# Quantised cross-attention and a top-2 mixture-of-experts block with tanh gates

A Trainium2 kernel in raw Bass, and a series of changes to it. Each change is traced through the code, then its result is given.

The kernel takes 16 tiles of 128 tokens through three stages: normalisation with projection and quantisation of queries, keys and values; attention over 16 heads; and a routed feed-forward block with eight experts and one shared expert. The sync engine issues the loads and stores, the tensor engine does the matmuls and transposes into PSUM, the scalar and vector engines read PSUM, and the Pool engine splits keys and computes normalisation factors. Each engine runs its own program, and named semaphores, raised by one per step and by 16 per DMA, order producers, consumers and buffer reuse. Many dependencies inside one engine are counted by `Chain`, whose `step` waits for the instruction it has just issued while `inc` only counts it. In the feed-forward stage, each tile's 2112 features are made in six chunks of 352 columns of `h_rows`, transposed in five groups through `M`, and summed by `down` into `OB[:, 0:C]`.

## The inputs

The reference program's inputs, by name, type and shape:

~~~text
x: float32 [32, 64, 256]
ctx_2048: float32 [32, 64, 256]
g_xattn: float32 [1]
g_ffn: float32 [1]
L0_xattn_Wq: float32 [256, 256]
L0_xattn_bq: float32 [256]
L0_xattn_Wkv: float32 [256, 512]
L0_xattn_bkv: float32 [512]
L0_xattn_Wp: float32 [256, 256]
L0_xattn_bp: float32 [256]
L0_ffn_router_weight: float32 [8, 256]
L0_ffn_gate_up_proj: float32 [8, 352, 256]
L0_ffn_down_proj: float32 [8, 256, 176]
L0_ffn_sh_gate_w: float32 [704, 256]
L0_ffn_sh_up_w: float32 [704, 256]
L0_ffn_sh_down_w: float32 [256, 704]
L0_ffn_shared_gate_w: float32 [1, 256]
~~~

## The kernel

This version passes the check below. Parts that the changes do not touch are left out, as marked.

~~~python
import concourse.bass as bass
from concourse import mybir
from contextlib import ExitStack
import math
F32 = mybir.dt.float32
BF16 = mybir.dt.bfloat16
F16 = mybir.dt.float16
U16 = mybir.dt.uint16
U8 = mybir.dt.uint8
U32 = mybir.dt.uint32
ALU = mybir.AluOpType
ACT = mybir.ActivationFunctionType
AX = mybir.AxisListType
P = 128
TOKENS = 2048
TILES = TOKENS // P
C = 256
CH = C // P
HEADS = 16
HD = C // HEADS
PAIRS = HEADS // 2
HALF = TOKENS // 2
KT = TOKENS // P
KTH = KT // 2
QUARTERS = TOKENS // 512
XPARTS = 4
UNITS = TILES * HEADS
EXPERTS = 8
I_MOE = 176
I_SH = 704
FEATS = EXPERTS * I_MOE + I_SH
CHUNK = 2 * I_MOE
CHUNKS = FEATS // CHUNK
BLOCKS = -(-FEATS // P)
LAST_BLOCK = FEATS - (BLOCKS - 1) * P
GROUPS = [(g, min(g + 4, BLOCKS)) for g in range(0, BLOCKS, 4)]
ROUND = 1.5 * 2.0 ** 23
MARK = 0x6400
MARKS = 2.0 ** 73 * (1 + MARK / 2.0 ** 23)
LN_EPS = 1e-5
Q_SCALE = 1.0 / math.sqrt(HD)
LN255 = math.log(255.0)
DVE_A, POOL_A = 6, 4
DVE_FRONT = 12
def build(nc, x, ctx_in, g_xattn, g_ffn, w_q, b_q, w_kv, b_kv, b_v_cols, w_p, b_p, w_route, w_gate, w_up, w_down, out):
    stack = ExitStack()
    with stack:
        def sb(name, shape, dt):
            return stack.enter_context(nc.sbuf_tensor(name, shape, dt))
        def pb(name, shape, dt=F32):
            return stack.enter_context(nc.psum_tensor(name, shape, dt))
        def sem(name):
            return stack.enter_context(nc.semaphore(name))
# ... lines 54 to 80 left out
        def carver(area):
            at = [0]
            def carve(n):
                at[0] += n
                return area[:, at[0] - n:at[0]]
            return carve
# ... lines 87 to 109 left out
        E = [sb(f"E{i}", [P, TOKENS], U16) for i in range(2)]
        PT = [sb(f"PT{i}", [P, HALF], BF16) for i in range(4)]
# ... lines 112 to 141 left out
        X = [pb(f"X{i}", [P, HALF]) for i in range(2)]
        M = [pb(f"M{i}", [P, 512]) for i in range(2)]
        TB = pb("TB", [P, 512])
        OB = pb("OB", [P, 512])
# ... lines 146 to 216 left out
        N_W = 6
        N_WL = 5
        N_FFW = 5
        N_PAD = 5
        def wait(eng, s, n):
            if isinstance(n, int) and n <= 0:
                return
            eng.wait_ge(s, n)
        def hold(eng):
            eng.sem_inc(s_held, 1)
        def after(t, s, k):
            return (t, s + k) if s + k < HEADS else (t + 1, s + k - HEADS)
        class Chain:
            def __init__(self, eng, s):
                self.eng, self.s, self.base, self.k = eng, s, 0, 0
            def at(self, base):
                self.base, self.k = base, 0
            def inc(self, ins):
                self.k += 1
                ins.then_inc(self.s, 1)
            def step(self, ins, held=False):
                self.inc(ins)
                self.eng.wait_ge(self.s, self.base + self.k)
                if held:
                    hold(self.eng)
        block = stack.enter_context(nc.Block())
        @block.sync
        def _(sp):
            def load(dst, src, done):
                sp.dma_start(dst, src).then_inc(done, 16)
            def tile_in(n, u):
                wait(sp, s_xt, n - 1)
                sp.dma_start(ctx_tile[u], ctx_in[n]).then_inc(s_ctx[u], 16)
            def load_x(i):
                part = slice(i * TILES // XPARTS, (i + 1) * TILES // XPARTS)
                sp.dma_start(x_all[:, part, :], x[part].rearrange("t p c -> p t c")).then_inc(s_x[i], 16)
            load_x(0)
            tile_in(0, 0)
            load(w_qk[:, :, 0:C], w_q.rearrange("(m p) n -> p m n", p=P), s_w)
            load(b_qk[:, 0:C], b_q.partition_broadcast(P), s_w)
            load_x(1)
            load(w_qk[:, :, C:2 * C], w_kv.rearrange("(m p) n -> p m n", p=P)[:, :, 0:C], s_w)
            load(w_v[:, :, :], w_kv.rearrange("(m p) n -> p m n", p=P)[:, :, C:2 * C], s_w)
            load(b_qk[:, C:2 * C], b_kv[0:C].partition_broadcast(P), s_w)
            load(b_v[:, :], b_v_cols, s_w)
            tile_in(1, 1)
            load_x(2)
            load_x(3)
            load(gates[:, 0:1], g_xattn.partition_broadcast(P), s_wl)
            load(gates[:, 1:2], g_ffn.partition_broadcast(P), s_wl)
            load(b_o[:, :], b_p.partition_broadcast(P), s_wl)
            load(w_o[:, :, :], w_p.rearrange("(m p) n -> p m n", p=P), s_wl)
            load(w_r[:, :, :], w_route.rearrange("(m p) n -> p m n", p=P), s_wl)
            sp.wait_ge(s_pad, N_PAD)
            for e in range(2):
                rows = slice(64 * (1 - e), 64 * (1 - e) + 64)
                for a in range(2):
                    sp.dma_start(q_cols[rows, e:HEADS:2, 1024 * a:1024 * (a + 1)],
                                 PT[0][rows, :].unsqueeze(1).broadcast_to([64, HEADS // 2, 1024])
                                 ).then_inc(s_zero, 16)
            with sp.Fori(1, TILES // 2) as i:
                for u in range(2):
                    tile_in(2 * i + u, u)
            sp.wait_ge(s_vra, 2)
            sp.wait_ge(s_vrd, 2)
            for m in range(CH):
                sp.dma_start(gu_w[:, m, 0, :], w_gate[m]).then_inc(s_ffw, 16)
                sp.dma_start(gu_w[:, m, 1, :], w_up[m]).then_inc(s_ffw, 16)
            sp.wait_ge(s_xs, 2 * HEADS * TILES)
            sp.dma_start(d_w[:, :, :], w_down.rearrange("(b p) n -> p b n", p=P)).then_inc(s_ffw, 16)
            with sp.Fori(0, TILES) as n:
                sp.wait_ge(s_fi, n + 1)
                sp.dma_start(out[n], x_all[:, n, :]).then_inc(s_out, 16)
            sp.wait_ge(s_out, 16 * TILES)
        @block.gpsimd
        def _(pool):
            chain = Chain(pool, s_pool)
            for ident in (id_f, id_h, id_b):
                chain.step(pool.memset(ident[:, :], 0.0))
                pool.affine_select(out=ident[:, :], in_=ident[:, :], compare_op=ALU.not_equal, fill=1.0, base=0,
                                   pattern=[[-1, P]], channel_multiplier=1).then_inc(s_id, 1)
            pool.memset(expo[:, :], -0.5).then_inc(s_id, 1)
            pool.iota(lanes[:, :], pattern=[[1, EXPERTS]], base=0, channel_multiplier=0,
                      allow_small_or_imprecise_dtypes=True).then_inc(s_id, 1)
            for u in range(2):
                pool.memset(q_pad[u], 0.0).then_inc(s_pad, 1)
            for u in range(2):
                pool.memset(k_pad[u], 0.0).then_inc(s_pad, 1)
            pool.memset(PT[0][:, :], 0.0).then_inc(s_pad, 1)
            pool.wait_ge(s_pad, N_PAD)
            pool.wait_ge(s_id, 5)
            for i in range(XPARTS):
                part = slice(i * TILES // XPARTS, (i + 1) * TILES // XPARTS)
                pool.wait_ge(s_stat, i + 1)
                chain.step(pool.tensor_scalar(vpe[:, part], mv[:, part, 1], LN_EPS, None, ALU.add))
                pool.tensor_tensor(rstd[:, part, 0], vpe[:, part], expo[:, part], ALU.pow).then_inc(s_rstd, 1)
            hat = k_hat.rearrange("p (h d) -> p h d", h=HEADS)
            rest = k_rest.rearrange("p (h d) -> p h d", h=HEADS)
            def split_k(n, u):
                chain.at(3 + XPARTS + POOL_A * n)
                pool.wait_ge(s_ki, n + 1)
                chain.step(pool.tensor_tensor(
                    hat, k_int[u].rearrange("p (h d) -> p h d", h=HEADS),
                    s_all[:, n, HEADS:2 * HEADS].unsqueeze(2).broadcast_to([P, HEADS, HD]), ALU.mult))
                wait(pool, s_kt, n - 1)
                hold(pool)
                chain.step(pool.tensor_copy(k_pad[u][:, :, 0, :], hat))
                chain.step(pool.tensor_tensor(rest, hat, k_pad[u][:, :, 0, :], ALU.subtract), held=True)
                chain.step(pool.tensor_copy(k_pad[u][:, :, 1, :], rest))
                pool.tensor_tensor(k_pad[u][:, :, 2, :], rest, k_pad[u][:, :, 1, :], ALU.subtract).then_inc(s_kp, 1)
                assert chain.k == POOL_A
            split_k(0, 0)
            split_k(1, 1)
            with pool.Fori(1, TILES // 2) as i:
                for u in range(2):
                    split_k(2 * i + u, u)
            end_a = 3 + XPARTS + POOL_A * TILES
            def front(n):
                wait(pool, s_x1, n)
                pool.tensor_tensor(x_bias, x_all[:, n, :], b_o[:, :], ALU.add).then_inc(s_xb, 1)
                pool.wait_ge(s_st2, n + 1)
                hold(pool)
                chain.at(end_a + n)
                chain.step(pool.tensor_scalar(vpe2, mv2[:, 1:2], LN_EPS, None, ALU.add))
                pool.tensor_tensor(rstd2, vpe2, expo[:, 0:1], ALU.pow).then_inc(s_rs2, 1)
            pool.wait_ge(s_wp, 4)
            pool.wait_ge(s_xs, 2 * HEADS * TILES)
            front(0)
            with pool.Fori(1, TILES) as n:
                front(n)
        @block.scalar
        def _(act):
            def copy_turned(n, u):
                act.wait_ge(s_xt, n + 1)
                wait(act, s_qkv, n - 1)
                act.activation(turned[u], X[0][:, 512 * u:512 * u + 512], ACT.Copy).then_inc(s_tc, 1)
            def store_v(n, u):
                act.wait_ge(s_qkv, n + 1)
                for m in range(CH):
                    last = act.activation(v_ch[:, m, bass.ts(n, P)], M[u][:, bass.ts(m, P)],
                                          ACT.Identity, bias=b_v[:, m:m + 1])
                last.then_inc(s_vev, 1)
            def store_q(n):
                act.wait_ge(s_qt, n + 1)
                for e in range(2):
                    rows = slice(64 * e, 64 * e + 64)
                    last = act.activation(q_cols[rows, e:HEADS:2, bass.ts(n, P)],
                                          TB[:, :].bitcast(BF16)[rows, :].rearrange("p (j n) -> p j n", j=PAIRS),
                                          ACT.Copy)
                last.then_inc(s_qe, 1)
            def stage_a(n, u, more=True):
                if more:
                    copy_turned(n + 1, 1 - u)
                store_v(n, u)
                if not isinstance(n, int) or n >= 2:
                    store_q(n - 2)
            copy_turned(0, 0)
            act.wait_ge(s_w, 16 * N_W)
            stage_a(0, 0)
            act.wait_ge(s_wl, 16 * N_WL)
            act.activation(tgates[:, :], gates[:, :], ACT.Tanh).then_inc(s_tg, 1)
            stage_a(1, 1)
            with act.Fori(1, TILES // 2 - 1) as i:
                for u in range(2):
                    stage_a(2 * i + u, u)
            stage_a(TILES - 2, 0)
            stage_a(TILES - 1, 1, False)
            store_q(TILES - 2)
            store_q(TILES - 1)
            def exp_half(t, s, half):
                U = HEADS * t + s
                j = 2 * s + half
                act.wait_ge(s_xs, 2 * U + half + 1)
                if half == 0:
                    act.wait_ge(s_bi, U + 1)
                    wait(act, s_tu, 2 * U - 2)
                act.activation(E[s % 2][:, :].bitcast(U8)[:, 2 * HALF * half:2 * HALF * (half + 1):2], X[half][:, :],
                               ACT.Exp, bias=bias[:, s % 4:s % 4 + 1], scale=s_all[:, t, s:s + 1],
                               accum_out=acc_all[:, t, j:j + 1]).then_inc(s_ex, 1)
            def store_second(t, s):
                U = HEADS * t + s
                act.wait_ge(s_tu, 2 * U + 2)
                wait(act, s_pv, 2 * U - 2)
                act.activation(PT[2 + s % 2][:, :], TB16, ACT.Copy, bias=-1024.0).then_inc(s_eb, 1)
            def attend(t, last):
                for s in range(HEADS):
                    exp_half(t, s, 1)
                    if s + 1 < HEADS or not last:
                        exp_half(*after(t, s, 1), 0)
                    store_second(t, s)
            def store_v_rows(i):
                k = 2 * i
                act.wait_ge(s_vt, k + 1)
                act.activation(v_rows[:, 4 * k:4 * k + 4, :].rearrange("p a c -> p (a c)"),
                               TB[:, :].bitcast(BF16), ACT.Copy).then_inc(s_vra, 1)
            act.wait_ge(s_mark, 2)
            store_v_rows(0)
# ... lines 414 to 419 left out
            def copy_att(n):
                act.wait_ge(s_at, n + 1)
                act.activation(att_t, TB[:, 0:C], ACT.Copy).then_inc(s_ac, 1)
            def copy_xn2(n):
                act.wait_ge(s_x2t, n + 1)
                wait(act, s_gu, CHUNKS * n)
                act.activation(xn2_t, TB[:, C:2 * C], ACT.Copy).then_inc(s_x2c, 1)
            def route(n):
                act.wait_ge(s_gap, n + 1)
                act.activation(e_gap, gap, ACT.Exp)
                act.activation(th_sh, logits[:, EXPERTS:EXPERTS + 1], ACT.Tanh, scale=0.5).then_inc(s_eg, 1)
            def tanh_chunk(n, c):
                act.wait_ge(s_gu, CHUNKS * n + c + 1)
                wait(act, s_ga, CHUNKS * n + c - 1)
                act.activation(th[c % 2], X[0][:, 512 * (c % 2):512 * (c % 2) + CHUNK], ACT.Tanh,
                               scale=0.5).then_inc(s_th, 1)
            def copy_h(n, g):
                a, b = GROUPS[g]
                rows = LAST_BLOCK if b - a == 1 else P
                act.wait_ge(s_ht, len(GROUPS) * n + g + 1)
                wait(act, s_dn, n)
                act.activation(h_cols[0:rows, a:b, :],
                               M[g % 2][0:rows, 0:P * (b - a)].rearrange(
                                   "p (b n) -> p b n", b=b - a), ACT.Copy).then_inc(s_hc, 1)
            def ffn(n, front):
                tanh_chunk(n, 0)
                tanh_chunk(n, 1)
                if front:
                    copy_att(n + 1)
                tanh_chunk(n, 2)
                copy_h(n, 0)
                tanh_chunk(n, 3)
                copy_h(n, 1)
                tanh_chunk(n, 4)
                tanh_chunk(n, 5)
                copy_h(n, 2)
                if front:
                    copy_xn2(n + 1)
                copy_h(n, 3)
                copy_h(n, 4)
                if front:
                    route(n + 1)
            copy_att(0)
            copy_xn2(0)
            route(0)
            ffn(0, True)
            with act.Fori(1, TILES - 1) as n:
                ffn(n, True)
            ffn(TILES - 1, False)
        @block.vector
        def _(dve):
            chain = Chain(dve, s_dve)
            for i in range(2):
                dve.memset(E[i][:, :].bitcast(F32), MARKS).then_inc(s_mark, 1)
            def statistics(i):
                tiles = range(i * TILES // XPARTS, (i + 1) * TILES // XPARTS)
                dve.wait_ge(s_x[i], 16)
                for n in tiles:
                    chain.inc(dve.bn_stats(stats[:, n, :], x_all[:, n, :]))
                dve.wait_ge(s_dve, chain.k)
                for n in tiles:
                    last = dve.bn_aggr(mv[:, n, :], stats[:, n, :])
                last.then_inc(s_stat, 1)
            def normalise(n, u, part=XPARTS - 1):
                dve.wait_ge(s_rstd, part + 1)
                wait(dve, s_xt, n - 1)
                dve.tensor_scalar(xn[u], x_all[:, n, :], mv[:, n, 0:1], rstd[:, n, :], ALU.subtract,
                                  ALU.mult).then_inc(s_xn, 1)
            def quantise(n, u):
                wait(dve, s_qp, n)
                dve.wait_ge(s_qkv, n + 1)
                dve.tensor_tensor(qk, X[1][:, 512 * u:512 * u + 512], b_qk[:, :], ALU.add).then_inc(s_qkb, 1)
                dve.wait_ge(s_qkb, n + 1)
                heads = qk.rearrange("p (h d) -> p h d", h=2 * HEADS)
                chain.step(dve.tensor_reduce(amax, heads, axis=AX.X, op=ALU.max,
                                             apply_absolute_value=True))
                chain.step(dve.tensor_scalar(s_all[:, n, :], amax, 1.0 / 127.0, 1e-8, ALU.mult, ALU.max))
                chain.inc(dve.tensor_scalar(nsq_all[:, n, :], s_all[:, n, 0:HEADS], -1.0, None, ALU.mult))
                chain.step(dve.reciprocal(r_step, s_all[:, n, :]))
                chain.step(dve.tensor_tensor(heads, heads, r_step.unsqueeze(2).broadcast_to(
                    [P, 2 * HEADS, HD]), ALU.mult))
                wait(dve, s_kp, n - 1)
                dve.tensor_scalar(k_int[u], qk[:, C:2 * C], ROUND, -ROUND, ALU.add, ALU.add).then_inc(s_ki, 1)
                wait(dve, s_qt, n - 1)
                dve.tensor_scalar(
                    q_pad[u][:, :, 0:3, :],
                    qk[:, 0:C].rearrange("p (h d) -> p h d", h=HEADS).unsqueeze(2).broadcast_to([P, HEADS, 3, HD]),
                    ROUND, -ROUND, ALU.add, ALU.add).then_inc(s_qp, 1)
            def store_k(n):
                dve.wait_ge(s_kt, n + 1)
                dve.tensor_copy(k_cols[:, :, bass.ts(n, P)], OB[:, :].bitcast(BF16).rearrange(
                    "p (j n) -> p j n", j=PAIRS)).then_inc(s_ke, 1)
            def v_maxima(n):
                dve.wait_ge(s_vev, n + 1)
                chain.inc(dve.tensor_reduce(v_amax_t[:, n, :], v_ch[:, :, bass.ts(n, P)], axis=AX.X, op=ALU.max,
                                            apply_absolute_value=True))
            def stage_a(n, u, more=True):
                chain.at(BASE_A + DVE_A * n)
                if more:
                    normalise(n + 2, u)
                quantise(n, u)
                v_maxima(n)
                assert chain.k == DVE_A
                if not isinstance(n, int) or n >= 2:
                    store_k(n - 2)
            statistics(0)
            dve.wait_ge(s_w, 16 * N_W)
            dve.tensor_scalar(w_qk[:, :, 0:C], w_qk[:, :, 0:C], Q_SCALE, None, ALU.mult).then_inc(s_wp, 1)
            chain.step(dve.tensor_scalar(b_qk[:, 0:C], b_qk[:, 0:C], Q_SCALE, None, ALU.mult))
            dve.wait_ge(s_stat, 1)
            normalise(0, 0, 0)
            normalise(1, 1, 0)
            for i in range(1, XPARTS):
                statistics(i)
            dve.wait_ge(s_stat, XPARTS)
            BASE_A = chain.k
            stage_a(0, 0)
            stage_a(1, 1)
            with dve.Fori(1, TILES // 2 - 1) as i:
                for u in range(2):
                    stage_a(2 * i + u, u)
            stage_a(TILES - 2, 0, False)
            stage_a(TILES - 1, 1, False)
            chain.at(BASE_A + DVE_A * TILES)
            dve.wait_ge(s_dve, chain.base)
            chain.step(dve.tensor_reduce(v_amax[:, :], v_amax_t.rearrange("p t m -> p m t"), axis=AX.X, op=ALU.max))
            chain.step(dve.tensor_scalar(v_step[:, :], v_amax[:, :], 1.0 / 127.0, 1e-8, ALU.mult, ALU.max))
            chain.step(dve.reciprocal(v_rstep[:, :], v_step[:, :]))
            for m in range(CH):
                chain.inc(dve.tensor_scalar(v_ch[:, m, :], v_ch[:, m, :], v_rstep[:, m:m + 1], ROUND, ALU.mult,
                                            ALU.add))
                store_k(TILES - CH + m)
                dve.wait_ge(s_dve, chain.base + chain.k)
                dve.tensor_scalar(v_ints[:, m, :], v_ch[:, m, :], -ROUND, None, ALU.add).then_inc(s_vi, 1)
            def store_v(i):
                k = 2 * i + 1
                dve.wait_ge(s_vt, k + 1)
                dve.tensor_copy(v_rows[:, 4 * k:4 * k + 4, :].rearrange("p a c -> p (a c)"),
                                OB[:, :].bitcast(BF16)).then_inc(s_vrd, 1)
            def reduce_quarter(t, s, k):
                U = HEADS * t + s
                dve.wait_ge(s_ms, QUARTERS * U + k + 1)
                dve.tensor_reduce(mx[:, s % 4, k:k + 1], M[k % 2][:, :], axis=AX.X, op=ALU.max).then_inc(s_mr, 1)
            def row_max(t, s):
                U = HEADS * t + s
                dve.wait_ge(s_mr, QUARTERS * (U + 1))
                dve.tensor_reduce(nmax[:, s % 4:s % 4 + 1], mx[:, s % 4, :], axis=AX.X, op=ALU.max).then_inc(s_nm, 1)
            def make_bias(t, s):
                U = HEADS * t + s
                dve.wait_ge(s_nm, U + 1)
                dve.tensor_scalar(bias[:, s % 4:s % 4 + 1], nmax[:, s % 4:s % 4 + 1], nsq_all[:, t, s:s + 1],
                                  LN255, ALU.mult, ALU.add).then_inc(s_bi, 1)
            def store_first(t, s):
                U = HEADS * t + s
                dve.wait_ge(s_tu, 2 * U + 1)
                wait(dve, s_pv, 2 * U - 3)
                dve.tensor_scalar(PT[s % 2][:, :], TB16, -1024.0, None, ALU.add).then_inc(s_ea, 1)
            def copy_o(t):
                dve.wait_ge(s_pv, 2 * HEADS * (t + 1))
                dve.tensor_copy(o_all[:, t, :], OB[:, 0:C]).then_inc(s_oc, 1)
            def attend(t, first, last):
                for s in range(HEADS):
# ... lines 582 to 603 left out
            for k in range(QUARTERS):
                reduce_quarter(0, 2, k)
            dve.wait_ge(s_tg, 1)
            dve.tensor_scalar(b_o[:, :], b_o[:, :], tgates[:, 0:1], None, ALU.mult).then_inc(s_wp, 1)
            dve.tensor_scalar(half_tgf[:, :], tgates[:, 1:2], 0.5, None, ALU.mult).then_inc(s_wp, 1)
            chain.step(dve.tensor_scalar(o_scale[:, :], v_step[:, :], tgates[:, 0:1], None, ALU.mult))
            for m in range(CH):
                last = dve.tensor_scalar(w_o[:, m, :], w_o[:, m, :], o_scale[:, m:m + 1], None, ALU.mult)
            last.then_inc(s_wp, 1)
            attend(0, True, False)
            with dve.Fori(1, TILES - 1) as t:
# ... lines 615 to 617 left out
            base_c = BASE_A + DVE_A * TILES + 6
            dve.wait_ge(s_wp, 4)
            acc = acc_all[:, :, :].rearrange("p t (h e) -> p (t h) e", e=2)
            dve.wait_ge(s_ex, 2 * HEADS * TILES)
# ... lines 622 to 627 left out
            def normalise_att(n):
                wait(dve, s_at, n)
                dve.tensor_tensor(att.rearrange("p (h d) -> p h d", h=HEADS),
                                  o_all[:, n, :].rearrange("p (h d) -> p h d", h=HEADS),
                                  rinv[:, n, :].unsqueeze(2).broadcast_to([P, HEADS, HD]),
                                  ALU.mult).then_inc(s_an, 1)
            def residual(n):
                dve.wait_ge(s_y, n + 1)
                dve.wait_ge(s_xb, n + 1)
                dve.tensor_tensor(x_all[:, n, :], OB[:, C:2 * C], x_bias, ALU.add).then_inc(s_x1, 1)
                dve.wait_ge(s_x1, n + 1)
                hold(dve)
                chain.step(dve.bn_stats(stats2, x_all[:, n, :]), held=True)
                dve.bn_aggr(mv2, stats2).then_inc(s_st2, 1)
            def normalise_x1(n):
                dve.wait_ge(s_st2, n + 1)
                dve.wait_ge(s_rs2, n + 1)
                wait(dve, s_x2t, n)
                dve.tensor_scalar(xn2, x_all[:, n, :], mv2[:, 0:1], rstd2, ALU.subtract, ALU.mult).then_inc(s_xn2, 1)
            def route(n):
                dve.wait_ge(s_lo, n + 1)
                dve.tensor_copy(logits, TB[:, 0:EXPERTS + 1]).then_inc(s_lc, 1)
                dve.wait_ge(s_lc, n + 1)
                hold(dve)
                chain.step(dve.max(top_v, logits[:, 0:EXPERTS]), held=True)
                chain.step(dve.max_index(top_i.bitcast(U32), top_v, logits[:, 0:EXPERTS]))
                chain.step(dve.tensor_copy(top_f, top_i.bitcast(U32)))
                dve.tensor_tensor(gap, top_v[:, 1:2], top_v[:, 0:1], ALU.subtract).then_inc(s_gap, 1)
                dve.wait_ge(s_eg, n + 1)
                chain.step(dve.tensor_scalar(den, e_gap, 1.0, None, ALU.add))
                chain.step(dve.reciprocal(share[:, 0:1], den))
                chain.step(dve.tensor_scalar(share[:, 1:2], e_gap, share[:, 0:1], None, ALU.mult))
                chain.step(dve.tensor_scalar(share, share, half_tgf[:, :], None, ALU.mult))
                for k in range(2):
                    chain.step(dve.tensor_scalar(pick[:, EXPERTS * k:EXPERTS * (k + 1)], lanes[:, :],
                                                 top_f[:, k:k + 1], share[:, k:k + 1], ALU.is_equal, ALU.mult))
                chain.step(dve.tensor_scalar(sig, th_sh, 0.5, 0.5, ALU.mult, ALU.add))
                chain.step(dve.tensor_tensor(comb_all[:, n, 0:EXPERTS], pick[:, 0:EXPERTS],
                                             pick[:, EXPERTS:2 * EXPERTS], ALU.add))
                dve.tensor_scalar(comb_all[:, n, EXPERTS:EXPERTS + 1], sig, half_tgf[:, :], None,
                                  ALU.mult).then_inc(s_co, 1)
            def chunk(n, c):
                G = X[0][:, 512 * (c % 2):512 * (c % 2) + CHUNK]
                Up = X[1][:, 512 * (c % 2):512 * (c % 2) + CHUNK]
                dve.wait_ge(s_th, CHUNKS * n + c + 1)
                dve.scalar_tensor_tensor(out=ga[c % 2], in0=th[c % 2], scalar=1.0, in1=G, op0=ALU.add,
                                         op1=ALU.mult).then_inc(s_ga, 1)
                dve.wait_ge(s_ga, CHUNKS * n + c + 1)
                if c == 0:
                    dve.wait_ge(s_co, n + 1)
                    wait(dve, s_ht, len(GROUPS) * n)
                for e, a, b in ([(2 * c, 0, I_MOE), (2 * c + 1, I_MOE, CHUNK)] if 2 * c < EXPERTS
                                else [(EXPERTS, 0, CHUNK)]):
                    last = dve.scalar_tensor_tensor(
                        out=h_rows[:, CHUNK * c + a:CHUNK * c + b], in0=ga[c % 2][:, a:b],
                        scalar=comb_all[:, n, e:e + 1], in1=Up[:, a:b], op0=ALU.mult, op1=ALU.mult)
                last.then_inc(s_h, 1)
            def final(n):
                dve.wait_ge(s_dn, n + 1)
                dve.tensor_tensor(x_all[:, n, :], x_all[:, n, :], OB[:, 0:C], ALU.add).then_inc(s_fi, 1)
            def ffn(n, front):
                chain.at(base_c + DVE_FRONT * (n + 1))
                chunk(n, 0)
                if front:
                    normalise_att(n + 1)
                chunk(n, 1)
                chunk(n, 2)
                if front:
                    residual(n + 1)
                chunk(n, 3)
                if front:
                    normalise_x1(n + 1)
                chunk(n, 4)
                chunk(n, 5)
                if front:
                    route(n + 1)
                    assert chain.k == DVE_FRONT, chain.k
                final(n)
            chain.at(base_c)
            normalise_att(0)
            residual(0)
            normalise_x1(0)
            route(0)
            ffn(0, True)
            with dve.Fori(1, TILES - 1) as n:
                ffn(n, True)
            ffn(TILES - 1, False)
        @block.tensor
        def _(pe):
            def turn_tile(n, u):
                pe.wait_ge(s_ctx[u], 16 * ((n - u) // 2 + 1) if isinstance(n, int) else 8 * (n - u) + 16)
                pe.wait_ge(s_xn, n + 1)
                wait(pe, s_tc, n - 1)
                for m in range(CH):
                    pe.transpose(X[0][:, 512 * u + P * m:512 * u + P * m + P], xn[u][:, bass.ts(m, P)], id_f[:, :])
                for m in range(CH):
                    last = pe.transpose(X[0][:, 512 * u + C + P * m:512 * u + C + P * m + P],
                                        ctx_tile[u][:, bass.ts(m, P)], id_f[:, :])
                last.then_inc(s_xt, 1)
            def project(n, u):
# ... lines 728 to 741 left out
            def turn_pads(n, u):
# ... lines 743 to 749 left out
                pe.wait_ge(s_kp, n + 1)
                wait(pe, s_ke, n)
                for j in range(PAIRS):
                    last = pe.transpose(OB[:, :].bitcast(BF16)[:, bass.ts(j, P)],
                                        k_pad[u][:, 2 * j:2 * j + 2, :, :].rearrange("p h r d -> p (h r d)"),
                                        id_b[:, :])
                last.then_inc(s_kt, 1)
            def stage_a(n, u, more=True):
                if more:
                    turn_tile(n + 1, 1 - u)
                project(n, u)
                if not isinstance(n, int) or n >= 2:
                    turn_pads(n - 2, u)
            pe.wait_ge(s_id, 5)
            pe.wait_ge(s_pad, N_PAD)
            turn_tile(0, 0)
            pe.wait_ge(s_w, 16 * N_W)
            pe.wait_ge(s_wp, 1)
            stage_a(0, 0)
            stage_a(1, 1)
# ... lines 770 to 776 left out
            def max_scores(t, s, k):
                wait(pe, s_mr, QUARTERS * (HEADS * t + s) + k - 1)
                pe.matmul(M[k % 2][:, :], q_cols[:, s, bass.ts(t, P)], k_cols[:, s // 2, bass.ts(k, 512)],
                          start=True, stop=True).then_inc(s_ms, 1)
            def exp_scores(t, s, half):
                wait(pe, s_ex, 2 * (HEADS * t + s) + half - 1)
                for b in range(2):
                    last = pe.matmul(X[half][:, bass.ts(b, 512)], q_cols[:, s, bass.ts(t, P)],
                                     k_cols[:, s // 2, HALF * half + 512 * b:HALF * half + 512 * b + 512],
                                     start=True, stop=True)
                last.then_inc(s_xs, 1)
            def turn_ints(t, s, half):
                U = HEADS * t + s
                pe.wait_ge(s_ex, 2 * U + half + 1)
                if half == 0:
                    wait(pe, s_eb, U)
                else:
                    pe.wait_ge(s_ea, U + 1)
                for k in range(KTH):
                    kt = KTH * half + k
                    last = pe.transpose(TB16[:, bass.ts(k, P)], E[s % 2][:, :].bitcast(F16)[:, bass.ts(kt, P)],
                                        id_h[:, :])
                last.then_inc(s_tu, 1)
            def times_v(t, s, half):
                U = HEADS * t + s
# ... lines 802 to 833 left out
            pe.wait_ge(s_qe, TILES)
            pe.wait_ge(s_zero, 64)
            pe.wait_ge(s_ke, TILES)
            pe.wait_ge(s_qkb, TILES)
            pe.wait_ge(s_vev, TILES)
# ... lines 839 to 865 left out
            def turn_att(n):
                pe.wait_ge(s_an, n + 1)
                wait(pe, s_x2c, n)
                wait(pe, s_lc, n)
                for m in range(CH):
                    last = pe.transpose(TB[:, bass.ts(m, P)], att[:, bass.ts(m, P)], id_f[:, :])
                last.then_inc(s_at, 1)
            def project_att(n):
                pe.wait_ge(s_ac, n + 1)
                wait(pe, s_fi, n - 1)
                for m in range(CH):
                    last = pe.matmul(OB[:, C:2 * C], att_t[:, bass.ts(m, P)], w_o[:, m, :], start=(m == 0),
                                     stop=(m == CH - 1))
                last.then_inc(s_y, 1)
            def turn_xn2(n):
                pe.wait_ge(s_xn2, n + 1)
                for m in range(CH):
                    last = pe.transpose(TB[:, C + P * m:C + P * m + P], xn2[:, bass.ts(m, P)], id_f[:, :])
                last.then_inc(s_x2t, 1)
            def route(n):
                pe.wait_ge(s_x2c, n + 1)
                for m in range(CH):
                    last = pe.matmul(TB[:, 0:EXPERTS + 1], xn2_t[:, bass.ts(m, P)], w_r[:, m, :], start=(m == 0),
                                     stop=(m == CH - 1))
                last.then_inc(s_lo, 1)
            def gate_up(n, c):
                if c == 0:
                    pe.wait_ge(s_x2c, n + 1)
                wait(pe, s_ga, CHUNKS * n + c - 1)
                wait(pe, s_h, CHUNKS * n + c - 1)
                for side in range(2):
                    for m in range(CH):
                        last = pe.matmul(X[side][:, 512 * (c % 2):512 * (c % 2) + CHUNK],
                                         xn2_t[:, bass.ts(m, P)], gu_w[:, m, side, CHUNK * c:CHUNK * (c + 1)],
                                         start=(m == 0), stop=(m == CH - 1))
                last.then_inc(s_gu, 1)
            def turn_h(n, g):
                a, b = GROUPS[g]
                done = -(-min(P * b, FEATS) // CHUNK)
                pe.wait_ge(s_h, CHUNKS * n + done)
                wait(pe, s_hc, len(GROUPS) * n + (g - 1 if g >= 2 else 0))
                if b - a == 1:
                    hold(pe)
                for k in range(a, b):
                    w = min(P, FEATS - P * k)
                    last = pe.transpose(M[g % 2][0:w, P * (k - a):P * (k - a) + P],
                                        h_rows[:, P * k:P * k + w], id_f[:, :])
                last.then_inc(s_ht, 1)
            def down(n, g, front):
                pe.wait_ge(s_hc, len(GROUPS) * n + g + 1)
                if g == 0 and front:
                    pe.wait_ge(s_x1, n + 2)
                for k in range(*GROUPS[g]):
                    w = min(P, FEATS - P * k)
                    last = pe.matmul(OB[:, 0:C], h_cols[0:w, k, :], d_w[0:w, k, :], start=(k == 0),
                                     stop=(k == BLOCKS - 1))
                if g == len(GROUPS) - 1:
                    last.then_inc(s_dn, 1)
            def ffn(n, front):
                gate_up(n, 0)
                gate_up(n, 1)
                if front:
                    turn_att(n + 1)
                gate_up(n, 2)
                if front:
                    project_att(n + 1)
                turn_h(n, 0)
                gate_up(n, 3)
                down(n, 0, front)
                turn_h(n, 1)
                gate_up(n, 4)
                down(n, 1, front)
                gate_up(n, 5)
                turn_h(n, 2)
                if front:
                    turn_xn2(n + 1)
                down(n, 2, front)
                turn_h(n, 3)
                turn_h(n, 4)
                if front:
                    route(n + 1)
                down(n, 3, front)
                down(n, 4, front)
            pe.wait_ge(s_wp, 4)
            pe.wait_ge(s_oc, TILES)
            turn_att(0)
            project_att(0)
            turn_xn2(0)
            route(0)
            pe.wait_ge(s_ffw, 16 * N_FFW)
            ffn(0, True)
            with pe.Fori(1, TILES - 1) as n:
                ffn(n, True)
            ffn(TILES - 1, False)
def kernel(**inputs):
    import numpy as np
    import concourse.bacc as bacc
    from concourse import mybir as mb
    from concourse.bass_utils import run_bass_kernel_spmd
    a = {k: np.asarray(v) for k, v in inputs.items()}
    gu = a["L0_ffn_gate_up_proj"]
    gate = np.concatenate([gu[:, :I_MOE].reshape(-1, C), a["L0_ffn_sh_gate_w"]])
    up = np.concatenate([gu[:, I_MOE:].reshape(-1, C), a["L0_ffn_sh_up_w"]])
    down = np.concatenate([a["L0_ffn_down_proj"].transpose(0, 2, 1).reshape(-1, C), a["L0_ffn_sh_down_w"].T])
    laid = {
        "x": a["x"].reshape(TILES, P, C),
        "ctx": a["ctx_2048"].reshape(TILES, P, C),
        "g_xattn": a["g_xattn"],
        "g_ffn": a["g_ffn"],
        "w_q": a["L0_xattn_Wq"],
        "b_q": a["L0_xattn_bq"],
        "w_kv": a["L0_xattn_Wkv"],
        "b_kv": a["L0_xattn_bkv"],
        "b_v_cols": a["L0_xattn_bkv"][C:].reshape(CH, P).T,
        "w_p": a["L0_xattn_Wp"],
        "b_p": a["L0_xattn_bp"],
        "w_route": np.concatenate([a["L0_ffn_router_weight"], a["L0_ffn_shared_gate_w"]]).T,
        "w_gate": gate.T.reshape(CH, P, FEATS),
        "w_up": up.T.reshape(CH, P, FEATS),
        "w_down": np.concatenate([down, np.zeros((BLOCKS * P - FEATS, C), down.dtype)]),
    }
    nc = bacc.Bacc("TRN2", target_bir_lowering=False, num_devices=1)
    arrays, args = {}, []
    for name, v in laid.items():
        arrays[f"in_{name}"] = np.ascontiguousarray(v)
        args.append(nc.dram_tensor(f"in_{name}", v.shape, mb.dt.from_np(v.dtype), kind="ExternalInput").ap())
    out = nc.dram_tensor("out_y", (TILES, P, C), mb.dt.float32, kind="ExternalOutput").ap()
    build(nc, *args, out)
    r = run_bass_kernel_spmd(nc, [arrays], core_ids=[0])
    return r.results[0]["out_y"].reshape(a["x"].shape)
~~~

## The check

Each version is built for the chip and then run in the instruction-level simulator with its race detector on. The run must end, and the outputs must be finite and agree with the reference within bounds. A version can fail by a data race (a PSUM bank conflict among them), a semaphore race, a deadlock, NaN or inf, wrong values, a read of memory that it has not written, or a refusal by the build. The simulator fills memory that was never written with NaN and refuses most reads of bytes that still belong to an earlier tile.

## Change 1, to the kernel above

~~~diff
--- before.py
+++ after.py
@@ -541,7 +541,6 @@
             stage_a(TILES - 2, 0, False)
             stage_a(TILES - 1, 1, False)
             chain.at(BASE_A + DVE_A * TILES)
-            dve.wait_ge(s_dve, chain.base)
             chain.step(dve.tensor_reduce(v_amax[:, :], v_amax_t.rearrange("p t m -> p m t"), axis=AX.X, op=ALU.max))
             chain.step(dve.tensor_scalar(v_step[:, :], v_amax[:, :], 1.0 / 127.0, 1e-8, ALU.mult, ALU.max))
             chain.step(dve.reciprocal(v_rstep[:, :], v_step[:, :]))
~~~

The change removes the vector engine's `dve.wait_ge(s_dve, chain.base)` that stood between the last `stage_a` and the `tensor_reduce` of `v_amax_t` into `v_amax`. Two things are to be checked: whether every `v_maxima` write to `v_amax_t` has completed before that `tensor_reduce` reads it, and whether the `s_dve` values awaited by the later `chain.step` calls still stand for the instructions they follow.

`v_maxima(n)` writes `v_amax_t[:, n, :]` through `chain.inc`, which raises `s_dve` without a wait. A stage counts six, and `v_maxima` is the sixth; the last `chain.step` before it awaits `BASE_A` + 6n + 5. For tiles 0 to 14 the first `chain.step` of the next stage awaits a larger count. After tile 15 comes only `store_k(13)`, which waits on `s_kt`, and then the `tensor_reduce` over all sixteen entries. Nothing that the vector engine awaits before the read reports that last `v_maxima`, and `BASE_A` + 96 is awaited nowhere before it. The write and the read of `v_amax_t` are unordered: a data race.

The Trainium skill's page "VectorE: DVE Perf Modes" reports stale reads between consecutive vector instructions, and none with one vector instruction between, as the copy in `store_k(13)` is here. The check's detector still demands a semaphore.

The removed line raised nothing. The `tensor_reduce` is still increment `BASE_A` + 97, and its `step` awaits `chain.base` + 1, so later counts stand. That wait follows the read and cannot order it.

Verdict: it fails with a data race.

Result: the version failed with a data race.

~~~text
RaceCondition: Single-core race (core 0)
READ(gu_w) without proper synchronization with prior op WRITE(gu_w) which is DVE instruction #209, but this READ is only synchronized with DVE instructions through #206.
Prior Instruction I-1749 : DVE TensorReduce wait:S[v_read]>=16 out=[dt.float32@gu_w_set+7870:[[8448, 128], [1, 2]]] in=[dt.float32@o_all_set+1920:[[4096, 128], [2048, 2], [1, 128]]] op=AluOpType.max axis=AxisListType.X apply_absolute_value=True  update:S[dve_chain]++1
Current Instruction I-1752 : DVE TensorReduce out=[dt.float32@v_amax_set:[[2, 128], [1, 2]]] in=[dt.float32@gu_w_set+7840:[[8448, 128], [1, 2], [2, 16]]] op=AluOpType.max axis=AxisListType.X  update:S[dve_chain]++1
~~~

## Change 2, to the kernel above

~~~diff
--- before.py
+++ after.py
@@ -267,14 +267,16 @@
             load(b_o[:, :], b_p.partition_broadcast(P), s_wl)
             load(w_o[:, :, :], w_p.rearrange("(m p) n -> p m n", p=P), s_wl)
             load(w_r[:, :, :], w_route.rearrange("(m p) n -> p m n", p=P), s_wl)
-            sp.wait_ge(s_pad, N_PAD)
-            for e in range(2):
+            for k in range(4):
+                for u in range(2):
+                    tile_in(2 * k + 2 + u, u)
+                if k == 0:
+                    sp.wait_ge(s_pad, N_PAD)
+                e, a = k // 2, k % 2
                 rows = slice(64 * (1 - e), 64 * (1 - e) + 64)
-                for a in range(2):
-                    sp.dma_start(q_cols[rows, e:HEADS:2, 1024 * a:1024 * (a + 1)],
-                                 PT[0][rows, :].unsqueeze(1).broadcast_to([64, HEADS // 2, 1024])
-                                 ).then_inc(s_zero, 16)
-            with sp.Fori(1, TILES // 2) as i:
+                sp.dma_start(q_cols[rows, e:HEADS:2, HALF * a:HALF * (a + 1)],
+                             PT[0][rows, :].unsqueeze(1).broadcast_to([64, PAIRS, HALF])).then_inc(s_zero, 16)
+            with sp.Fori(5, TILES // 2) as i:
                 for u in range(2):
                     tile_in(2 * i + u, u)
             sp.wait_ge(s_vra, 2)
@@ -364,12 +366,17 @@
                                           TB[:, :].bitcast(BF16)[rows, :].rearrange("p (j n) -> p j n", j=PAIRS),
                                           ACT.Copy)
                 last.then_inc(s_qe, 1)
+            def store_k(n):
+                act.wait_ge(s_kt, n + 1)
+                act.activation(k_cols[:, :, bass.ts(n, P)], OB[:, :].bitcast(BF16).rearrange(
+                    "p (j n) -> p j n", j=PAIRS), ACT.Copy).then_inc(s_ke, 1)
             def stage_a(n, u, more=True):
                 if more:
                     copy_turned(n + 1, 1 - u)
                 store_v(n, u)
                 if not isinstance(n, int) or n >= 2:
                     store_q(n - 2)
+                    store_k(n - 2)
             copy_turned(0, 0)
             act.wait_ge(s_w, 16 * N_W)
             stage_a(0, 0)
@@ -381,8 +388,9 @@
                     stage_a(2 * i + u, u)
             stage_a(TILES - 2, 0)
             stage_a(TILES - 1, 1, False)
-            store_q(TILES - 2)
-            store_q(TILES - 1)
+            for n in range(TILES - 2, TILES):
+                store_q(n)
+                store_k(n)
             def exp_half(t, s, half):
                 U = HEADS * t + s
                 j = 2 * s + half
@@ -505,10 +513,6 @@
                     q_pad[u][:, :, 0:3, :],
                     qk[:, 0:C].rearrange("p (h d) -> p h d", h=HEADS).unsqueeze(2).broadcast_to([P, HEADS, 3, HD]),
                     ROUND, -ROUND, ALU.add, ALU.add).then_inc(s_qp, 1)
-            def store_k(n):
-                dve.wait_ge(s_kt, n + 1)
-                dve.tensor_copy(k_cols[:, :, bass.ts(n, P)], OB[:, :].bitcast(BF16).rearrange(
-                    "p (j n) -> p j n", j=PAIRS)).then_inc(s_ke, 1)
             def v_maxima(n):
                 dve.wait_ge(s_vev, n + 1)
                 chain.inc(dve.tensor_reduce(v_amax_t[:, n, :], v_ch[:, :, bass.ts(n, P)], axis=AX.X, op=ALU.max,
@@ -520,8 +524,6 @@
                 quantise(n, u)
                 v_maxima(n)
                 assert chain.k == DVE_A
-                if not isinstance(n, int) or n >= 2:
-                    store_k(n - 2)
             statistics(0)
             dve.wait_ge(s_w, 16 * N_W)
             dve.tensor_scalar(w_qk[:, :, 0:C], w_qk[:, :, 0:C], Q_SCALE, None, ALU.mult).then_inc(s_wp, 1)
@@ -546,10 +548,8 @@
             chain.step(dve.tensor_scalar(v_step[:, :], v_amax[:, :], 1.0 / 127.0, 1e-8, ALU.mult, ALU.max))
             chain.step(dve.reciprocal(v_rstep[:, :], v_step[:, :]))
             for m in range(CH):
-                chain.inc(dve.tensor_scalar(v_ch[:, m, :], v_ch[:, m, :], v_rstep[:, m:m + 1], ROUND, ALU.mult,
+                chain.step(dve.tensor_scalar(v_ch[:, m, :], v_ch[:, m, :], v_rstep[:, m:m + 1], ROUND, ALU.mult,
                                             ALU.add))
-                store_k(TILES - CH + m)
-                dve.wait_ge(s_dve, chain.base + chain.k)
                 dve.tensor_scalar(v_ints[:, m, :], v_ch[:, m, :], -ROUND, None, ALU.add).then_inc(s_vi, 1)
             def store_v(i):
                 k = 2 * i + 1
~~~

The change moves `store_k` from the vector engine to the scalar engine and interleaves the four zero-fill DMAs into `q_cols` with eight `tile_in` loads. Two things are to be checked: whether every `tile_in` and zero fill is still issued once, behind the `s_xt` and `s_pad` counts it needs, and whether `store_k`'s waits on `s_kt` in the scalar queue leave every engine able to advance.

`tile_in(0, 0)` and `tile_in(1, 1)` stay ahead. `tile_in(2 * k + 2 + u, u)` covers tiles 2 to 9 and `sp.Fori(5, TILES // 2)` covers 10 to 15, sixteen in all. From tile 2 on, each waits for `s_xt` at n - 1, raised by `turn_tile(n - 2)`, the last reader of that `ctx_tile[u]`. `e, a = k // 2, k % 2` names each fill once, making the 64 on `s_zero`. The `s_pad` wait at `k == 0` precedes the first fill, and Pool raises all five counts from memsets that wait for no load. Loads and fills keep their guards.

On the scalar queue `store_k(n - 2)` closes `stage_a(n)`. The tensor engine raises `s_kt` to n - 1 at the end of its own `stage_a(n)`. The transposes there wait for `s_kp` at n - 1, fed by `quantise(n - 2)`, and for `s_ke` at n - 2, from `store_k(n - 3)` one scalar stage back. Neither needs a later scalar instruction, so no circle forms. Stages 2 to 15 store tiles 0 to 13 and the tail loop 14 and 15, which meets `pe.wait_ge(s_ke, TILES)`.

Verdict: it passes the check.

Result: the version passed the check.

## Change 3, on top of change 2

~~~diff
--- before.py
+++ after.py
@@ -449,8 +449,11 @@
                 act.activation(h_cols[0:rows, a:b, :],
                                M[g % 2][0:rows, 0:P * (b - a)].rearrange(
                                    "p (b n) -> p b n", b=b - a), ACT.Copy).then_inc(s_hc, 1)
-            def ffn(n, front):
+            def ffn(n, front, back=True):
                 tanh_chunk(n, 0)
+                if back:
+                    copy_h(n - 1, 3)
+                    copy_h(n - 1, 4)
                 tanh_chunk(n, 1)
                 if front:
                     copy_att(n + 1)
@@ -460,20 +463,20 @@
                 copy_h(n, 1)
                 tanh_chunk(n, 4)
                 tanh_chunk(n, 5)
-                copy_h(n, 2)
                 if front:
                     copy_xn2(n + 1)
-                copy_h(n, 3)
-                copy_h(n, 4)
+                copy_h(n, 2)
                 if front:
                     route(n + 1)
             copy_att(0)
             copy_xn2(0)
             route(0)
-            ffn(0, True)
+            ffn(0, True, False)
             with act.Fori(1, TILES - 1) as n:
                 ffn(n, True)
             ffn(TILES - 1, False)
+            copy_h(TILES - 1, 3)
+            copy_h(TILES - 1, 4)
         @block.vector
         def _(dve):
             chain = Chain(dve, s_dve)
@@ -675,6 +678,8 @@
                 dve.wait_ge(s_ga, CHUNKS * n + c + 1)
                 if c == 0:
                     dve.wait_ge(s_co, n + 1)
+                    wait(dve, s_ht, len(GROUPS) * n - 2)
+                if c == 4:
                     wait(dve, s_ht, len(GROUPS) * n)
                 for e, a, b in ([(2 * c, 0, I_MOE), (2 * c + 1, I_MOE, CHUNK)] if 2 * c < EXPERTS
                                 else [(EXPERTS, 0, CHUNK)]):
@@ -685,12 +690,14 @@
             def final(n):
                 dve.wait_ge(s_dn, n + 1)
                 dve.tensor_tensor(x_all[:, n, :], x_all[:, n, :], OB[:, 0:C], ALU.add).then_inc(s_fi, 1)
-            def ffn(n, front):
+            def ffn(n, front, back=True):
                 chain.at(base_c + DVE_FRONT * (n + 1))
                 chunk(n, 0)
                 if front:
                     normalise_att(n + 1)
                 chunk(n, 1)
+                if back:
+                    final(n - 1)
                 chunk(n, 2)
                 if front:
                     residual(n + 1)
@@ -702,16 +709,16 @@
                 if front:
                     route(n + 1)
                     assert chain.k == DVE_FRONT, chain.k
-                final(n)
             chain.at(base_c)
             normalise_att(0)
             residual(0)
             normalise_x1(0)
             route(0)
-            ffn(0, True)
+            ffn(0, True, False)
             with dve.Fori(1, TILES - 1) as n:
                 ffn(n, True)
             ffn(TILES - 1, False)
+            final(TILES - 1)
         @block.tensor
         def _(pe):
             def turn_tile(n, u):
@@ -915,15 +922,23 @@
                 pe.wait_ge(s_hc, len(GROUPS) * n + g + 1)
                 if g == 0 and front:
                     pe.wait_ge(s_x1, n + 2)
+                elif g == 0:
+                    pe.wait_ge(s_fi, n)
                 for k in range(*GROUPS[g]):
                     w = min(P, FEATS - P * k)
                     last = pe.matmul(OB[:, 0:C], h_cols[0:w, k, :], d_w[0:w, k, :], start=(k == 0),
                                      stop=(k == BLOCKS - 1))
                 if g == len(GROUPS) - 1:
                     last.then_inc(s_dn, 1)
-            def ffn(n, front):
+            def ffn(n, front, back=True):
                 gate_up(n, 0)
+                if back:
+                    turn_h(n - 1, 3)
+                    turn_h(n - 1, 4)
                 gate_up(n, 1)
+                if back:
+                    down(n - 1, 3, True)
+                    down(n - 1, 4, True)
                 if front:
                     turn_att(n + 1)
                 gate_up(n, 2)
@@ -936,16 +951,12 @@
                 gate_up(n, 4)
                 down(n, 1, front)
                 gate_up(n, 5)
-                turn_h(n, 2)
                 if front:
                     turn_xn2(n + 1)
+                turn_h(n, 2)
                 down(n, 2, front)
-                turn_h(n, 3)
-                turn_h(n, 4)
                 if front:
                     route(n + 1)
-                down(n, 3, front)
-                down(n, 4, front)
             pe.wait_ge(s_wp, 4)
             pe.wait_ge(s_oc, TILES)
             turn_att(0)
@@ -953,10 +964,14 @@
             turn_xn2(0)
             route(0)
             pe.wait_ge(s_ffw, 16 * N_FFW)
-            ffn(0, True)
+            ffn(0, True, False)
             with pe.Fori(1, TILES - 1) as n:
                 ffn(n, True)
             ffn(TILES - 1, False)
+            for g in (3, 4):
+                turn_h(TILES - 1, g)
+            for g in (3, 4):
+                down(TILES - 1, g, False)
 def kernel(**inputs):
     import numpy as np
     import concourse.bacc as bacc
~~~

The change defers groups 3 and 4 of `turn_h`, `copy_h` and `down`, and `final`, into the next tile's `ffn`, and puts `turn_xn2` ahead of `turn_h(n, 2)`. Two things are to be checked: whether the split `s_ht` waits in `chunk` protect every `h_rows` column still to be transposed, and whether `final(n - 1)` reads `OB[:, 0:C]` before `down(n, 0)` overwrites it.

`CHUNK` is 352 and a full group spans 512 columns, so chunks 0 to 3 write `h_rows` columns 0 to 1407, while deferred groups 3 and 4 read 1536 to 2111. The tensor engine still turns groups in order, with `turn_h(n - 1, 3)` and `turn_h(n - 1, 4)` before `turn_h(n, 0)`. Hence 5n - 2 at chunk 0 means groups 0 to 2 of the previous tile are turned, columns 0 to 1535. Chunk 4 writes 1408 to 1759 and waits for 5n, all five groups. Those two turns follow `gate_up(n, 0)` and need only the previous tile's chunks and its copies through group 2, so the wait is reachable and every column is protected.

`final(n - 1)` raises `s_fi` to n. With `front`, `project_att(n + 1)` evaluates `wait(pe, s_fi, n - 1)` to n and stands ahead of `down(n, 0)` on the tensor engine. The `s_dn` that `final(n - 1)` needs comes from `down(n - 1, 4)`, issued before `project_att(n + 1)`. The last tile has no `project_att`; there `pe.wait_ge(s_fi, n)` awaits 15. The read of `OB[:, 0:C]` is finished first for every tile.

Verdict: it passes the check.

Result: the version passed the check.

## Change 4, on top of change 3

~~~diff
--- before.py
+++ after.py
@@ -449,11 +449,8 @@
                 act.activation(h_cols[0:rows, a:b, :],
                                M[g % 2][0:rows, 0:P * (b - a)].rearrange(
                                    "p (b n) -> p b n", b=b - a), ACT.Copy).then_inc(s_hc, 1)
-            def ffn(n, front, back=True):
+            def ffn(n, front):
                 tanh_chunk(n, 0)
-                if back:
-                    copy_h(n - 1, 3)
-                    copy_h(n - 1, 4)
                 tanh_chunk(n, 1)
                 if front:
                     copy_att(n + 1)
@@ -463,20 +460,20 @@
                 copy_h(n, 1)
                 tanh_chunk(n, 4)
                 tanh_chunk(n, 5)
+                copy_h(n, 2)
                 if front:
                     copy_xn2(n + 1)
-                copy_h(n, 2)
+                copy_h(n, 3)
+                copy_h(n, 4)
                 if front:
                     route(n + 1)
             copy_att(0)
             copy_xn2(0)
             route(0)
-            ffn(0, True, False)
+            ffn(0, True)
             with act.Fori(1, TILES - 1) as n:
                 ffn(n, True)
             ffn(TILES - 1, False)
-            copy_h(TILES - 1, 3)
-            copy_h(TILES - 1, 4)
         @block.vector
         def _(dve):
             chain = Chain(dve, s_dve)
~~~

The change returns the scalar engine's `ffn` to copying all five groups of tile `n` within that tile, with `copy_h(n, 2)` before `copy_xn2(n + 1)`, leaving the other engines' order alone. Two things are to be checked: whether `turn_h(n, 2)` can finish without `copy_xn2(n + 1)`, and whether `turn_h(n, 3)` and `turn_h(n, 4)` can finish without anything the scalar engine issues after `copy_h(n, 4)`.

`copy_h(n, 2)` waits for `s_ht` at 5n + 3. On the tensor engine `turn_xn2(n + 1)` comes first and waits only for `s_xn2`, raised by `normalise_x1(n + 1)` after `chunk(n, 3)`. `turn_h(n, 2)` then needs `s_h` at 6n + 5, since 1536 columns take five chunks, and `s_hc` at 5n + 1, from `copy_h(n, 0)`. The first wait for `s_x2c` at n + 2 is in `route(n + 1)`, behind both. So `turn_h(n, 2)` finishes without `copy_xn2(n + 1)`.

`turn_h(n, 3)` and `turn_h(n, 4)` sit after `gate_up(n + 1, 0)`, or in the tail for the last tile. On the way the tensor engine awaits `s_hc` at 5n + 3 and, except for the last tile, `s_x2c` at n + 2, both from scalar copies ahead of `copy_h(n, 3)`. The turns need `s_h` at 6n + 6, from `chunk(n, 5)`, which precedes the vector engine's `route(n + 1)` and its wait on `s_eg`. Its last scalar input is `tanh_chunk(n, 5)`, also issued earlier. The scalar `route(n + 1)` is needed by none of them, and the copies keep their order and count.

Verdict: it passes the check.

Result: the version passed the check.

## Change 5, on top of change 3

~~~diff
--- before.py
+++ after.py
@@ -922,8 +922,6 @@
                 pe.wait_ge(s_hc, len(GROUPS) * n + g + 1)
                 if g == 0 and front:
                     pe.wait_ge(s_x1, n + 2)
-                elif g == 0:
-                    pe.wait_ge(s_fi, n)
                 for k in range(*GROUPS[g]):
                     w = min(P, FEATS - P * k)
                     last = pe.matmul(OB[:, 0:C], h_cols[0:w, k, :], d_w[0:w, k, :], start=(k == 0),
~~~

The change removes the tensor engine's wait on `s_fi` at group 0 of `down` when `front` is false, which is the last tile. Two things are to be checked: whether the remaining waits order `final(TILES - 2)`'s read of `OB[:, 0:C]` before `down(TILES - 1, 0)` writes it, and whether the `s_x1` wait gives that order for all earlier tiles.

In `ffn(TILES - 1, False)` the tensor engine runs no `project_att`, so its `s_fi` wait is absent too. Before `down(n, 0)` there, the strongest vector counts it has awaited are `s_h` at 6n + 2, in `turn_h(n, 0)` because 512 columns take two chunks, and `s_ga` at 6n + 2, in `gate_up(n, 3)`. `s_hc` comes from `copy_h(n, 0)`, which itself waits for that `turn_h`. All this reaches the vector engine only through `chunk(n, 1)`.

`final(n - 1)` is the very next vector instruction, and nothing awaited reports it. Its read of `OB[:, 0:C]` and the first `down` matmul, with `start=(k == 0)`, are unordered accesses to one PSUM bank. The Trainium skill's page "PSUM — Partial Sum Buffer" calls such an overlap a collision that the hardware does not arbitrate.

On earlier tiles `s_x1` at n + 2 comes from `residual(n + 1)`, which awaits `s_y` from `project_att(n + 1)`, which awaits `s_fi` at n. That chain holds `final(n - 1)` in order, but the last tile has no such chain: the check finds a race on `OB`.

Verdict: it fails with a data race.

Result: the version failed with a data race.

~~~text
PsumBankConflict: PSUM bank conflict (core 0): PE WRITE(OB) and the earlier DVE READ(OB) both use PSUM bank 7, partitions 0-31, and nothing orders them: the earlier instruction is DVE instruction #2585 and engine PE is only synchronized with DVE instructions through #2584. Two engines may not access one 2048-byte PSUM bank within the same 32-partition quadrant at the same time, reads included and whether or not their bytes overlap (here partitions 0-127 on DVE and 0-127 on PE): the bank is one single-ported RAM per partition and the hardware does not arbitrate. On trn2 the NEFF runs to completion and NRT reports TRAINIUM_NC_ERROR_TYPE_PSUM_COLLISION (NRT_EXEC_COMPLETED_WITH_ERR, code 1004), a colliding read can return corrupted data and a colliding Activation or DVE write is mostly dropped; measured for every pairing of a PE write, an Activation read or write and a DVE read or write in one block, clean across quadrants and across banks. Order the two with a semaphore wait, or put them on different banks. (neuron-cc's scheduler fences such pairs, in a pass concourse does not run; Tile serializes the accesses to each PSUM bank.)
[cut]
~~~

## Change 6, on top of change 3

~~~diff
--- before.py
+++ after.py
@@ -690,14 +690,12 @@
             def final(n):
                 dve.wait_ge(s_dn, n + 1)
                 dve.tensor_tensor(x_all[:, n, :], x_all[:, n, :], OB[:, 0:C], ALU.add).then_inc(s_fi, 1)
-            def ffn(n, front, back=True):
+            def ffn(n, front):
                 chain.at(base_c + DVE_FRONT * (n + 1))
                 chunk(n, 0)
                 if front:
                     normalise_att(n + 1)
                 chunk(n, 1)
-                if back:
-                    final(n - 1)
                 chunk(n, 2)
                 if front:
                     residual(n + 1)
@@ -709,12 +707,13 @@
                 if front:
                     route(n + 1)
                     assert chain.k == DVE_FRONT, chain.k
+                final(n)
             chain.at(base_c)
             normalise_att(0)
             residual(0)
             normalise_x1(0)
             route(0)
-            ffn(0, True, False)
+            ffn(0, True)
             with dve.Fori(1, TILES - 1) as n:
                 ffn(n, True)
             ffn(TILES - 1, False)
~~~

The change moves the vector engine's `final` from the next tile's `ffn` back to the end of `ffn(n)`, while the other engines keep their deferred order. Two things are to be checked: whether `down(n, 4)` can raise `s_dn` without anything the vector engine issues after `final(n)`, and whether `final` adds `OB[:, 0:C]` into each `x_all[:, n, :]` exactly once before the store to `out`.

`final(n)` now waits for `s_dn` at n + 1 after the vector engine's `route(n + 1)`. Except for the last tile's, which closes the program, `down(n, 4)` runs in the tensor engine's next `ffn`, behind `gate_up(n + 1, 0)` and `gate_up(n + 1, 1)`, whose largest vector waits are `s_ga` and `s_h` at 6n + 6. `chunk(n, 5)` raises both before `final(n)`. The scalar copies of groups 3 and 4 follow `tanh_chunk(n + 1, 0)`, which needs `s_ga` only at 6n + 5. No later vector instruction is required, so this wait ends.

The vector program calls `ffn` 1 + 14 + 1 times, and each call now ends in `final(n)`, sixteen updates. The line `final(TILES - 1)` after `ffn(TILES - 1, False)` was added by the version it starts from, and the diff does not remove it. That makes seventeen, with the last tile's update issued twice in succession.

The second call waits for `s_dn` at 16, which the first already awaited, and nothing on the vector engine waits for the first call's `s_fi`. It reads `x_all[:, n, :]` while the first write is unordered: a data race. Even in order, `OB[:, 0:C]` would be added twice.

Verdict: it fails with a data race.

Result: the version failed with a data race.

~~~text
RaceCondition: Single-core race (core 0)
READ(x_all) without proper synchronization with prior op WRITE(x_all) which is DVE instruction #2596, but this READ is only synchronized with DVE instructions through #2595.
Prior Instruction I-3244 : DVE TensorTensor wait:S[down_done]>=16 out=[dt.float32@x_all_set+3840:[[4096, 128], [1, 256]]] in=[dt.float32@x_all_set+3840:[[4096, 128], [1, 256]], dt.float32@OB_set:[[512, 128], [1, 256]]] op=AluOpType.add  update:S[final_done]++1
Current Instruction I-3246 : DVE TensorTensor wait:S[down_done]>=16 out=[dt.float32@x_all_set+3840:[[4096, 128], [1, 256]]] in=[dt.float32@x_all_set+3840:[[4096, 128], [1, 256]], dt.float32@OB_set:[[512, 128], [1, 256]]] op=AluOpType.add  update:S[final_done]++1
~~~
